# A change to a kernel

A Trainium2 kernel in Tile for eight cores. Each change is traced through the code before it is run; then its result is given, and at the end why.

## The inputs

From the reference program:

~~~python
kernel_name = 'mk_seq_postln_d1_jaxref_r8_5b0756'
~~~

The reference program's inputs, by name, type and shape, before any split over the cores:

~~~text
L0_attn_x: bfloat16 [32, 256, 128]
L0_attn_W_kv_down: bfloat16 [128, 128]
L0_attn_W_k_up: bfloat16 [128, 128]
L0_attn_W_v_up: bfloat16 [128, 128]
L0_attn_W_q: bfloat16 [128, 128]
L0_attn_W_q_rope: bfloat16 [128, 32]
L0_attn_W_k_rope: bfloat16 [128, 32]
L0_attn_W_o: bfloat16 [128, 128]
L0_ffn_Wg: bfloat16 [128, 8]
L0_ffn_Wu: bfloat16 [8, 128, 256]
L0_ffn_Wd: bfloat16 [8, 256, 128]
L0_ffn_W1: bfloat16 [128, 256]
L0_ffn_W2: bfloat16 [256, 128]
~~~

## The kernel

This version passes the check below.

~~~python
import math
from contextlib import ExitStack
import ml_dtypes
import numpy as np
import concourse.bass as bass
from concourse import mybir
AF = mybir.ActivationFunctionType
ALU = mybir.AluOpType
AX = mybir.AxisListType
BF = mybir.dt.bfloat16
F32 = mybir.dt.float32
ET = mybir.EngineType
PSUM = bass.MemoryType.PSUM
NB = 4
T = 256
D = 128
NH = 16
HD = 8
DR = 32
SCALE = 1.0 / math.sqrt(HD + DR)
EPS = 1e-5
def input_shard_spec():
    return {"L0_attn_x": (("core_a", "core_b", "hbm"), None, None)}
def _consts():
    inv = 1.0 / 10000.0 ** (np.arange(0, DR, 2, dtype=np.float32) / DR)
    fr = np.outer(np.arange(T, dtype=np.float32), inv).astype(np.float32)
    cos, sin = np.cos(fr).T, np.sin(fr).T
    tab = np.concatenate([cos, cos, -sin, sin] * 2, axis=0).astype(np.float32)
    p = np.arange(128)
    maskc = np.stack([((p % 64 >= 32) | ((p % 64) // 8 == j)) for j in range(4)], 1).astype(np.float32)
    f32 = np.concatenate([tab, maskc], axis=1)
    sel = np.zeros((128, 128), np.float32)
    for r in range(2):
        for m in range(32):
            for h in range(2):
                sel[64 * h + m, 64 * r + 32 + m] = sel[64 * h + 32 + m, 64 * r + 32 + m] = 1
    bf = np.concatenate([np.eye(128), sel, np.full((128, 128), 1.0 / 128)], axis=1).astype(ml_dtypes.bfloat16)
    return f32, bf
def kernel(tc, ins, outs):
    nc = tc.nc
    out = outs[0]
    x = ins["L0_attn_x"]
    V, A, PE, G = nc.vector, nc.scalar, nc.tensor, nc.gpsimd
    cf_np, cb_np = _consts()
    cf_d = nc.inline_tensor(cf_np, name="cf32")
    cb_d = nc.inline_tensor(cb_np, name="cbf16")
    dsc = nc.dram_tensor("cwscratch", [NB, 16, 128], BF)
    with ExitStack() as es:
        sb = es.enter_context(tc.tile_pool(name="sb", bufs=1))
        wk = es.enter_context(tc.tile_pool(name="wk", bufs=2))
        pS = es.enter_context(tc.tile_pool(name="pS", bufs=2, space=PSUM))
        pO = es.enter_context(tc.tile_pool(name="pO", bufs=1, space=PSUM))
        pM = es.enter_context(tc.tile_pool(name="pM", bufs=3, space=PSUM))
        def mtile(name):
            return pM.tile([128, 512], F32, name=name, tag="m")
        A.preload_act_table_set("natural_log_exp_and_others")
        xn = sb.tile([128, NB, 2, D], BF, name="xn")
        xs = sb.tile([128, NB, 2, D], BF, name="xs")
        xv = x.rearrange("b (p s) d -> p b s d", s=2)
        xnv = x.rearrange("b (s p) d -> p b s d", s=2)
        cb = sb.tile([128, 384], BF, name="cb")
        cf = sb.tile([128, 260], F32, name="cf")
        wkd = sb.tile([128, 128], BF, name="wkd")
        wup = sb.tile([128, 288], BF, name="wup")
        wq = sb.tile([128, 128], BF, name="wq")
        wqr = sb.tile([128, 32], BF, name="wqr")
        wo = sb.tile([128, 128], BF, name="wo")
        wgb = sb.tile([128, 8], BF, name="wgb")
        wu = sb.tile([128, 9, 256], BF, name="wu")
        wd = sb.tile([128, 9, 2, 128], BF, name="wd")
        nc.sync.dma_start(out=xn[:, 0], in_=xnv[:, 0])
        nc.scalar.dma_start(out=cb[:], in_=cb_d[:, :])
        nc.gpsimd.dma_start(out=wup[:, 0:128], in_=ins["L0_attn_W_k_up"][:, :])
        nc.sync.dma_start(out=wkd[:], in_=ins["L0_attn_W_kv_down"][:, :])
        nc.scalar.dma_start(out=wqr[:], in_=ins["L0_attn_W_q_rope"][:, :])
        nc.gpsimd.dma_start(out=wup[:, 256:288], in_=ins["L0_attn_W_k_rope"][:, :])
        nc.sync.dma_start(out=wq[:], in_=ins["L0_attn_W_q"][:, :])
        nc.scalar.dma_start(out=cf[:], in_=cf_d[:, :])
        nc.gpsimd.dma_start(out=wup[:, 128:256], in_=ins["L0_attn_W_v_up"][:, :])
        nc.sync.dma_start(out=xn[:, 1:4], in_=xnv[:, 1:4])
        nc.sync.dma_start(out=wo[:], in_=ins["L0_attn_W_o"][:, :])
        nc.sync.dma_start(out=wgb[:], in_=ins["L0_ffn_Wg"][:, :])
        nc.sync.dma_start(out=xs[:], in_=xv)
        nc.sync.dma_start(out=wu[:, 8, :], in_=ins["L0_ffn_W1"][:, :])
        nc.sync.dma_start(out=wd[:, 8], in_=ins["L0_ffn_W2"].rearrange("(a f) d -> f a d", f=128))
        nc.sync.dma_start(out=wu[:, 0:8, :], in_=ins["L0_ffn_Wu"].rearrange("e d f -> d e f"))
        nc.sync.dma_start(out=wd[:, 0:8], in_=ins["L0_ffn_Wd"].rearrange("e (a f) d -> f e a d", f=128))
        idb, sel, avg = cb[:, 0:128], cb[:, 128:256], cb[:, 256:384]
        tab, maskc = cf[:, 0:256], cf[:, 256:260]
        wqE = sb.tile([128, 2, 2, 64], BF, name="wqE")
        wkE = sb.tile([128, 2, 2, 64], BF, name="wkE")
        wt = sb.tile([128, 128], BF, name="wt")
        wv = sb.tile([128, 128], BF, name="wv")
        epsb = sb.tile([128, 1], F32, name="epsb")
        vaug = sb.tile([128, 8, NH, 9], BF, name="vaug")
        pwm = sb.tile([128, 2], F32, name="pwm")
        pwe = sb.tile([128, 16], F32, name="pwe")
        V.memset(wqE[:], 0.0)
        V.memset(wkE[:], 0.0)
        V.memset(epsb[:], EPS)
        V.memset(vaug[:, 0:2, :, 8:9], 1.0)
        G.memset(vaug[:, 2:8, :, 8:9], 1.0)
        G.memset(pwm[:], -0.5)
        G.memset(pwe[:], math.e)
        xT = sb.tile([128, NB, T], BF, name="xT")
        kT = sb.tile([128, NB, 2, T], BF, name="kT")
        qm = sb.tile([128, NB, 2, 4, T], BF, name="qm")
        at = sb.tile([128, NB, 2, NH, HD], BF, name="at")
        aT = sb.tile([128, NB, T], BF, name="aT")
        z = sb.tile([128, NB, 2, D], BF, name="z")
        zT = sb.tile([128, NB, T], BF, name="zT")
        cwb = sb.tile([128, NB, 8, 2, 128], BF, name="cwb")
        wg4 = sb.tile([128, 4, 8], BF, name="wg4")
        tr = sb.tile([128, NB, T], BF, name="tr")
        def xpose(b):
            px = mtile("px")
            pxb = px[:, 0:128].bitcast(BF)
            for s in range(2):
                PE.transpose(pxb[:, s * 128 : s * 128 + 128], xn[:, b, s, :], idb)
            V.tensor_copy(xT[:, b, :], pxb)
        def fold_a():
            pt = mtile("pt")
            ptb = pt[:, 0:64].bitcast(BF)
            PE.transpose(ptb, wkd[:], idb)
            wkdT = sb.tile([128, 128], BF, name="wkdT")
            V.tensor_copy(wkdT[:], ptb)
            V.tensor_copy(wqE[:, :, :, 0:32], wq[:].rearrange("p (g r c) -> p g r c", g=2, r=2))
            V.tensor_copy(wt[:, 0:32], wqr[:])
            V.tensor_copy(wt[:, 32:48], wqr[:, 16:32])
            V.tensor_copy(wt[:, 48:64], wqr[:, 0:16])
            return wkdT
        def fold_b(wkdT):
            pf = mtile("pf")
            PE.matmul(pf[:, 0:288], wkdT[:], wup[:], start=True, stop=True)
            A.copy(wt[:, 64:96], pf[:, 256:288])
            A.copy(wt[:, 96:112], pf[:, 272:288])
            A.copy(wt[:, 112:128], pf[:, 256:272])
            A.copy(wv[:], pf[:, 128:256])
            V.tensor_copy(wkE[:, :, :, 0:32], pf[:, 0:128].rearrange("p (g r c) -> p g r c", g=2, r=2))
        def gate_setup():
            pt = mtile("pt")
            ptb = pt[:, 0:64].bitcast(BF)
            PE.transpose(ptb, wo[:], idb)
            woT = sb.tile([128, 128], BF, name="woT")
            V.tensor_copy(woT[:], ptb)
            pg = mtile("pg")
            PE.matmul(pg[:, 0:8], avg, wgb[:], start=True, stop=True)
            wgc = sb.tile([128, 8], F32, name="wgc")
            V.tensor_tensor(wgc[:], wgb[:], pg[:, 0:8], op=ALU.subtract)
            V.tensor_copy(wg4[:, 0], wgc[:])
            V.tensor_tensor(wg4[:, 1], wgc[:], wg4[:, 0], op=ALU.subtract)
            pw = mtile("pw")
            PE.matmul(pw[:, 0:8], woT[:], wg4[:, 0], start=True, stop=False)
            PE.matmul(pw[:, 0:8], woT[:], wg4[:, 1], start=False, stop=True)
            V.tensor_copy(wg4[:, 2], pw[:, 0:8])
            V.tensor_tensor(wg4[:, 3], pw[:, 0:8], wg4[:, 2], op=ALU.subtract)
        def proj_t(b):
            ptt = mtile("ptt")
            PE.matmul(ptt[:, 0:256], wt[:], xT[:, b, :], start=True, stop=True)
            V.tensor_tensor(tr[:, b], ptt[:, 0:256], tab, op=ALU.mult)
        def proj_k(b):
            pk = pM.tile([128, 2, 256], F32, name="pk", tag="m")
            for g in range(2):
                PE.matmul(pk[:, g, :], wkE[:, g].rearrange("p r c -> p (r c)"), xT[:, b, :], start=True, stop=False)
                PE.matmul(pk[:, g, :], sel[64:128], tr[64:128, b], start=False, stop=True, tile_position=(64, 0))
            if b == 0:
                A.copy(kT[:, b], pk[:])
            else:
                V.tensor_copy(kT[:, b], pk[:])
        def proj_q(b):
            pq = pM.tile([128, 2, 256], F32, name="pq", tag="m")
            for g in range(2):
                PE.matmul(pq[:, g, :], wqE[:, g].rearrange("p r c -> p (r c)"), xT[:, b, :], start=True, stop=False)
                PE.matmul(pq[:, g, :], sel[0:64], tr[0:64, b], start=False, stop=True, tile_position=(0, 0))
            qT = wk.tile([128, 2, T], BF, name="qT")
            V.tensor_copy(qT[:], pq[:])
            for j in range(4):
                V.tensor_scalar(qm[:, b, :, j, :], qT[:], maskc[:, j : j + 1], None, op0=ALU.mult)
        def proj_v(b):
            pv = mtile("pv")
            for qt in range(2):
                PE.matmul(pv[:, qt * 128 : qt * 128 + 128], xT[:, b, qt * 128 : qt * 128 + 128], wv[:], start=True, stop=True)
            A.copy(vaug[:, 2 * b : 2 * b + 2, :, 0:8], pv[:, 0:256].rearrange("p (n h d) -> p n h d", n=2, h=NH))
        STEPS = [(b, g, kt, jp) for b in range(NB) for g in range(2) for (kt, jp) in ((0, 0), (0, 1), (1, 0))]
        prs = {}
        pos = {}
        def scores(i):
            b, g, kt, jp = STEPS[i]
            s = pS.tile([128, 2, 512], F32, name="s")
            for r in range(2):
                rs = slice(64 * r, 64 * r + 64)
                rhs = qm[rs, b, g, 2 * jp : 2 * jp + 2, :] if kt == 0 else qm[rs, b, g, :, 128:256]
                PE.matmul(s[:, r, :], kT[rs, b, g, kt * 128 : kt * 128 + 128], rhs, start=True, stop=True, tile_position=(64 * r, 0))
            pr = wk.tile([128, 2, 512], BF, name="pr", bufs=6)
            A.activation(pr[:], s[:], AF.Exp, scale=SCALE)
            if kt == 0:
                dv = pr[:].rearrange("p r (j q) -> p (r j) q", q=256)[:, :, 0:128]
            else:
                dv = pr[:].rearrange("p r (j q) -> p (r j) q", q=128)
            n = 4 if kt == 0 else 8
            G.affine_select(dv, dv, pattern=[[0, n], [1, 128]], compare_op=ALU.is_ge, fill=0.0, base=0, channel_multiplier=-1)
            prs[i] = pr
        def pv_mm(i):
            b, g, kt, jp = STEPS[i]
            pr = prs.pop(i)
            first = i % 6 == 0
            if first:
                pos[b] = pO.tile([128, 2, NH, 9], F32, name="po", tag="o", padded_shape=None) if False else pO.tile([128, 512], F32, name="po", tag="o")
            po = pos[b][:, 0:288].rearrange("p (a h c) -> p a h c", a=2, h=NH)
            for r in range(2):
                for jj in range(2 if kt == 0 else 4):
                    h = 8 * g + 4 * r + (2 * jp + jj if kt == 0 else jj)
                    if kt == 0:
                        for qt in (1, 0):
                            c = jj * 256 + qt * 128
                            PE.matmul(po[:, qt, h, :], pr[:, r, c : c + 128], vaug[:, 2 * b, h, :], start=first, stop=(qt == 0), skip_group_check=True)
                            first = False
                    else:
                        PE.matmul(po[:, 1, h, :], pr[:, r, jj * 128 : jj * 128 + 128], vaug[:, 2 * b + 1, h, :], start=False, stop=True, skip_group_check=True)
            if i % 6 == 5:
                rc = wk.tile([128, 2, NH, 1], F32, name="rc")
                V.reciprocal(rc[:], po[:, :, :, 8:9])
                V.tensor_tensor(at[:, b], po[:, :, :, 0:8], rc[:].to_broadcast([128, 2, NH, HD]), op=ALU.mult)
        def fin1(b):
            pa = mtile("pa")
            pab = pa[:, 0:128].bitcast(BF)
            for qt in range(2):
                PE.transpose(pab[:, qt * 128 : qt * 128 + 128], at[:, b, qt].rearrange("p h d -> p (h d)"), idb)
            V.tensor_copy(aT[:, b], pab)
        cws = {}
        def fin2(b, use_act):
            pw = mtile("pw")
            av = aT[:, b].rearrange("h (p s) -> h s p", s=2)
            xTv = xT[:, b].rearrange("h (p s) -> h s p", s=2)
            for s in range(2):
                PE.matmul(pw[:, s * 128 : s * 128 + 128], av[:, s, :], wo[:], start=True, stop=True)
            for s in range(2):
                lg = pw[:, 256 + s * 8 : 264 + s * 8]
                PE.matmul(lg, xTv[:, s, :], wg4[:, 0], start=True, stop=False)
                PE.matmul(lg, xTv[:, s, :], wg4[:, 1], start=False, stop=False)
                PE.matmul(lg, av[:, s, :], wg4[:, 2], start=False, stop=False)
                PE.matmul(lg, av[:, s, :], wg4[:, 3], start=False, stop=True)
            lg = pw[:, 256:272].rearrange("p (s e) -> p s e", s=2)
            u = wk.tile([128, 2, D], F32, name="u")
            V.tensor_tensor(u[:], pw[:, 0:256].rearrange("p (s d) -> p s d", s=2), xs[:, b], op=ALU.add)
            mx = wk.tile([128, 2, 8], F32, name="mx")
            for s in range(2):
                V.max(mx[:, s], lg[:, s])
            dl = wk.tile([128, 2, 8], F32, name="dl")
            mk = wk.tile([128, 2, 8], F32, name="mk")
            V.tensor_tensor(dl[:], lg, mx[:, :, 0:1].to_broadcast([128, 2, 8]), op=ALU.subtract)
            V.tensor_tensor(mk[:], lg, mx[:, :, 1:2].to_broadcast([128, 2, 8]), op=ALU.is_ge)
            st = wk.tile([128, 2, 6], F32, name="st")
            mv = wk.tile([128, 2, 2], F32, name="mv")
            for s in range(2):
                V.bn_stats(st[:, s], u[:, s])
                V.bn_aggr(mv[:, s], st[:, s])
            rs = wk.tile([128, 2, 1], F32, name="rs")
            if use_act:
                A.activation(rs[:], mv[:, :, 1:2], AF.Ln, bias=epsb[:])
                A.activation(rs[:], rs[:], AF.Exp, scale=-0.5)
            else:
                V.tensor_scalar(rs[:], mv[:, :, 1:2], EPS, None, op0=ALU.add)
                G.tensor_tensor(rs[:], rs[:], pwm[:].unsqueeze(2), op=ALU.pow)
            for s in range(2):
                V.tensor_scalar(z[:, b, s], u[:, s], mv[:, s, 0:1], rs[:, s, 0:1], op0=ALU.subtract, op1=ALU.mult)
            V.tensor_tensor(dl[:], dl[:], rs[:].to_broadcast([128, 2, 8]), op=ALU.mult)
            ex = wk.tile([128, 2, 8], F32, name="ex")
            if use_act:
                A.activation(ex[:], dl[:], AF.Exp)
            else:
                G.tensor_tensor(ex[:], pwe[:].rearrange("p (s e) -> p s e", s=2), dl[:], op=ALU.pow)
            V.tensor_tensor(ex[:], ex[:], mk[:], op=ALU.mult)
            sm = wk.tile([128, 2], F32, name="sm")
            V.reduce_sum(sm[:], ex[:], axis=AX.X)
            V.reciprocal(sm[:], sm[:])
            cw = wk.tile([128, 8, 2], BF, name="cw")
            V.tensor_tensor(cw[:].rearrange("p e s -> p s e"), ex[:], sm[:].unsqueeze(2).to_broadcast([128, 2, 8]), op=ALU.mult)
            cws[b] = cw
        def fin3(b):
            pz = mtile("pz")
            pzb = pz[:, 0:128].bitcast(BF)
            for s in range(2):
                PE.transpose(pzb[:, s * 128 : s * 128 + 128], z[:, b, s], idb)
            V.tensor_copy(zT[:, b], pzb)
        def fin4(b):
            pc = mtile("pc")
            pcb = pc[0:16, 0:64].bitcast(BF)
            PE.transpose(pcb, cws.pop(b)[:].rearrange("p e s -> p (e s)"), idb)
            cwT = wk.tile([16, 128], BF, name="cwT")
            V.tensor_copy(cwT[:], pcb)
            nc.sync.dma_start(out=dsc[b], in_=cwT[:])
            nc.sync.dma_start(out=cwb[:, b].rearrange("q e s p -> q (e s p)"), in_=dsc[b].flatten().unsqueeze(0).to_broadcast([128, 2048]))
        UNITS = []
        for pr_ in range(2):
            UNITS.append(("sh", pr_, None))
            for b in (2 * pr_, 2 * pr_ + 1):
                UNITS += [("ex", b, e) for e in range(0, 8, 2)]
        hts = {}
        pys = {}
        ev = sb.tile([128, NB, 8, 2 * D], BF, name="ev")
        yo = sb.tile([128, NB, 2, D], BF, name="yo")
        def up(i):
            kind, a, e = UNITS[i]
            pu = pS.tile([128, 2, 512], F32, name="s")
            h = wk.tile([128, 2, 512], BF, name="h", bufs=3)
            if kind == "sh":
                for ft in range(2):
                    PE.matmul(pu[:, ft, :], wu[:, 8, ft * 128 : ft * 128 + 128], zT[:, 2 * a : 2 * a + 2, :], start=True, stop=True)
                A.activation(h[:], pu[:], AF.Gelu)
            else:
                for k in range(2):
                    for ft in range(2):
                        PE.matmul(pu[:, k, ft * 256 : ft * 256 + 256], wu[:, e + k, ft * 128 : ft * 128 + 128], zT[:, a, :], start=True, stop=True)
                A.activation(h[:], pu[:], AF.Gelu)
                h2 = wk.tile([128, 2, 512], BF, name="h2", bufs=3)
                V.tensor_tensor(
                    h2[:].rearrange("f k (a t) -> f k a t", a=2),
                    h[:].rearrange("f k (a t) -> f k a t", a=2),
                    cwb[:, a, e : e + 2].rearrange("f k s p -> f k (s p)").unsqueeze(2).to_broadcast([128, 2, 2, 256]),
                    op=ALU.mult,
                )
                h = h2
            hts[i] = h
        def down(i):
            kind, a, e = UNITS[i]
            h = hts.pop(i)
            if kind == "sh":
                for b in (2 * a, 2 * a + 1):
                    pys[b] = pM.tile([128, 512], F32, name="py", tag="m") if b % 2 == 0 else pO.tile([128, 512], F32, name="po", tag="o")
                    for ft in range(2):
                        for s in range(2):
                            c = (b % 2) * 256 + s * 128
                            PE.matmul(pys[b][:, s * 128 : s * 128 + 128], h[:, ft, c : c + 128], wd[:, 8, ft, :], start=(ft == 0 and s == 0), stop=False, skip_group_check=True)
            else:
                for k in range(2):
                    for ft in range(2):
                        for s in range(2):
                            c = ft * 256 + s * 128
                            PE.matmul(pys[a][:, s * 128 : s * 128 + 128], h[:, k, c : c + 128], wd[:, e + k, ft, :], start=False, stop=(e + k == 7 and ft == 1), skip_group_check=True)
        def finish(b, cc):
            u2 = wk.tile([128, 2, D], F32, name="u2")
            V.tensor_tensor(u2[:], pys[b][:, 0:256].rearrange("p (s d) -> p s d", s=2), z[:, b], op=ALU.add)
            st = wk.tile([128, 2, 6], F32, name="st")
            mv = wk.tile([128, 2, 2], F32, name="mv")
            for s in range(2):
                V.bn_stats(st[:, s], u2[:, s])
                V.bn_aggr(mv[:, s], st[:, s])
            rs = wk.tile([128, 2, 1], F32, name="rs")
            if b == NB - 1:
                A.activation(rs[:], mv[:, :, 1:2], AF.Ln, bias=epsb[:])
                A.activation(rs[:], rs[:], AF.Exp, scale=-0.5)
            else:
                V.tensor_scalar(rs[:], mv[:, :, 1:2], EPS, None, op0=ALU.add)
                G.tensor_tensor(rs[:], rs[:], pwm[:].unsqueeze(2), op=ALU.pow)
            for s in range(2):
                V.tensor_scalar(yo[:, b, s], u2[:, s], mv[:, s, 0:1], rs[:, s, 0:1], op0=ALU.subtract, op1=ALU.mult)
            inc = cc.remote_dma_broadcast_einops(
                ev[:, b], yo[:, b].rearrange("p s d -> p (s d)"), remote_sem=cc.sems[b], repeat="R p c -> S p R c"
            )
            cc.wait_inc(cc.sems[b], inc, acquire=[ev[:, b]])
            ov = out.rearrange("(r b) (p s) d -> p b r (s d)", b=NB, s=2)[:, b]
            nc.sync.dma_start(out=ov[:, 0:4], in_=ev[:, b, 0:4])
            nc.scalar.dma_start(out=ov[:, 4:8], in_=ev[:, b, 4:8])
        with tc.collective(replica_groups=[list(range(8))], shared_outs=[ev[:]], sems=NB) as cc, tc.manual_schedule(engines={ET.PE}):
            xpose(0)
            wkdT = fold_a()
            fold_b(wkdT)
            proj_t(0)
            proj_k(0)
            proj_q(0)
            bg = {}
            def add(i, f, *a):
                bg.setdefault(i, []).append((f, a))
            add(0, proj_v, 0)
            for b in (1, 2, 3):
                add(0, xpose, b)
            add(1, gate_setup)
            for b in range(1, NB):
                o = 6 * (b - 1)
                add(o + 1, proj_t, b)
                add(o + 2, proj_k, b)
                add(o + 3, proj_q, b)
                add(o + 4, proj_v, b)
            for b in range(NB):
                o = 6 * (b + 1)
                add(o + 3, fin1, b)
                add(o + 4, fin2, b, b < NB - 1)
                add(o + 7, fin3, b)
                add(o + 9, fin4, b)
            NS = len(STEPS)
            NU = len(UNITS)
            LAG, MLAG = 3, 2
            for i in range(NS + NU + MLAG):
                if i < NS:
                    scores(i)
                elif i - NS < NU:
                    up(i - NS)
                if 0 <= i - LAG < NS:
                    pv_mm(i - LAG)
                for f, a in bg.pop(i, []):
                    f(*a)
                u = i - NS - MLAG
                if u >= 0:
                    down(u)
                    kind, a, e = UNITS[u]
                    if kind == "ex" and e == 6:
                        finish(a, cc)
            assert not bg
~~~

## The check

Each version is built for the chip and then run in the instruction-level simulator with its race detector on. The run must end, and the outputs must be finite and agree with the reference within bounds. A version can fail by a data race, a semaphore race, a deadlock, NaN or inf, wrong values, a read of memory that it has not written, or a refusal by the build. The simulator fills memory that was never written with NaN and refuses most reads of bytes that still belong to an earlier tile. Tile gives a tile its slot at its first write; tiles of one tag take their slots in the order in which the code first writes them, while other ready work may be reordered; a deadlock over slots is found when the kernel is built.

## Change 1, to the kernel above

~~~diff
--- before.py
+++ after.py
@@ -102,6 +102,10 @@
         G.memset(vaug[:, 2:8, :, 8:9], 1.0)
         G.memset(pwm[:], -0.5)
         G.memset(pwe[:], math.e)
+        rcp = sb.tile([128, NB, 2, NH], F32, name="rcp")
+        badi = sb.tile([1, NB], mybir.dt.int32, name="badi")
+        onec = sb.tile([128, 1], BF, name="onec")
+        G.memset(onec[:], 1.0)
         xT = sb.tile([128, NB, T], BF, name="xT")
         kT = sb.tile([128, NB, 2, T], BF, name="kT")
         qm = sb.tile([128, NB, 2, 4, T], BF, name="qm")
@@ -218,9 +222,9 @@
                     else:
                         PE.matmul(po[:, 1, h, :], pr[:, r, jj * 128 : jj * 128 + 128], vaug[:, 2 * b + 1, h, :], start=False, stop=True, skip_group_check=True)
             if i % 6 == 5:
-                rc = wk.tile([128, 2, NH, 1], F32, name="rc")
-                V.reciprocal(rc[:], po[:, :, :, 8:9])
-                V.tensor_tensor(at[:, b], po[:, :, :, 0:8], rc[:].to_broadcast([128, 2, NH, HD]), op=ALU.mult)
+                rc = rcp[:, b].unsqueeze(3)
+                V.reciprocal(rc, po[:, :, :, 8:9])
+                V.tensor_tensor(at[:, b], po[:, :, :, 0:8], rc.to_broadcast([128, 2, NH, HD]), op=ALU.mult)
         def fin1(b):
             pa = mtile("pa")
             pab = pa[:, 0:128].bitcast(BF)
@@ -291,11 +295,30 @@
             V.tensor_copy(cwT[:], pcb)
             nc.sync.dma_start(out=dsc[b], in_=cwT[:])
             nc.sync.dma_start(out=cwb[:, b].rearrange("q e s p -> q (e s p)"), in_=dsc[b].flatten().unsqueeze(0).to_broadcast([128, 2048]))
+        def check(b):
+            rv = rcp[:, b].rearrange("p a h -> p (a h)")
+            g1 = wk.tile([128, 32], F32, name="g1")
+            g2 = wk.tile([128, 32], F32, name="g2")
+            gs = wk.tile([128, 1], F32, name="gs")
+            gb = wk.tile([128, 1], BF, name="gb")
+            V.tensor_scalar(g1[:], rv, 1e-18, None, op0=ALU.is_gt)
+            V.scalar_tensor_tensor(g2[:], rv, 1e18, g1[:], op0=ALU.is_lt, op1=ALU.mult)
+            V.reduce_sum(gs[:], g2[:], axis=AX.X)
+            V.tensor_copy(gb[:], gs[:])
+            pb = mtile("pb")
+            PE.matmul(pb[0:1, 0:1], gb[:], onec[:], start=True, stop=True)
+            V.tensor_scalar(badi[:, b : b + 1], pb[0:1, 0:1], 4095.5, None, op0=ALU.is_lt)
+        def guard(b):
+            bad = nc.values_load(badi[:, b : b + 1], engines=[ET.Pool], min_val=0, max_val=1)
+            with tc.If(bad != 0, preferred_fallthrough_block=False):
+                G.memset(at[:, b], 0.0)
         UNITS = []
         for pr_ in range(2):
+            b = 2 * pr_
+            UNITS += [("ex", b, e) for e in range(0, 6, 2)]
             UNITS.append(("sh", pr_, None))
-            for b in (2 * pr_, 2 * pr_ + 1):
-                UNITS += [("ex", b, e) for e in range(0, 8, 2)]
+            UNITS.append(("ex", b, 6))
+            UNITS += [("ex", b + 1, e) for e in range(0, 8, 2)]
         hts = {}
         pys = {}
         ev = sb.tile([128, NB, 8, 2 * D], BF, name="ev")
@@ -303,17 +326,19 @@
         def up(i):
             kind, a, e = UNITS[i]
             pu = pS.tile([128, 2, 512], F32, name="s")
-            h = wk.tile([128, 2, 512], BF, name="h", bufs=3)
+            keep = hts.get(i)
             if kind == "sh":
+                h = keep if keep is not None else wk.tile([128, 2, 512], BF, name="h", bufs=3)
                 for ft in range(2):
                     PE.matmul(pu[:, ft, :], wu[:, 8, ft * 128 : ft * 128 + 128], zT[:, 2 * a : 2 * a + 2, :], start=True, stop=True)
                 A.activation(h[:], pu[:], AF.Gelu)
             else:
+                h = wk.tile([128, 2, 512], BF, name="h", bufs=3)
                 for k in range(2):
                     for ft in range(2):
                         PE.matmul(pu[:, k, ft * 256 : ft * 256 + 256], wu[:, e + k, ft * 128 : ft * 128 + 128], zT[:, a, :], start=True, stop=True)
                 A.activation(h[:], pu[:], AF.Gelu)
-                h2 = wk.tile([128, 2, 512], BF, name="h2", bufs=3)
+                h2 = keep if keep is not None else wk.tile([128, 2, 512], BF, name="h2", bufs=3)
                 V.tensor_tensor(
                     h2[:].rearrange("f k (a t) -> f k a t", a=2),
                     h[:].rearrange("f k (a t) -> f k a t", a=2),
@@ -322,22 +347,30 @@
                 )
                 h = h2
             hts[i] = h
+        def get_py(b):
+            if b in pys:
+                return False
+            pys[b] = pM.tile([128, 512], F32, name="py", tag="m") if b % 2 == 0 else pO.tile([128, 512], F32, name="po", tag="o")
+            return True
         def down(i):
             kind, a, e = UNITS[i]
             h = hts.pop(i)
             if kind == "sh":
                 for b in (2 * a, 2 * a + 1):
-                    pys[b] = pM.tile([128, 512], F32, name="py", tag="m") if b % 2 == 0 else pO.tile([128, 512], F32, name="po", tag="o")
+                    first = get_py(b)
                     for ft in range(2):
                         for s in range(2):
                             c = (b % 2) * 256 + s * 128
-                            PE.matmul(pys[b][:, s * 128 : s * 128 + 128], h[:, ft, c : c + 128], wd[:, 8, ft, :], start=(ft == 0 and s == 0), stop=False, skip_group_check=True)
-            else:
+                            PE.matmul(pys[b][:, s * 128 : s * 128 + 128], h[:, ft, c : c + 128], wd[:, 8, ft, :], start=first, stop=False, skip_group_check=True)
+                            first = False
+            else:
+                first = get_py(a)
                 for k in range(2):
                     for ft in range(2):
                         for s in range(2):
                             c = ft * 256 + s * 128
-                            PE.matmul(pys[a][:, s * 128 : s * 128 + 128], h[:, k, c : c + 128], wd[:, e + k, ft, :], start=False, stop=(e + k == 7 and ft == 1), skip_group_check=True)
+                            PE.matmul(pys[a][:, s * 128 : s * 128 + 128], h[:, k, c : c + 128], wd[:, e + k, ft, :], start=first, stop=(e + k == 7 and ft == 1), skip_group_check=True)
+                            first = False
         def finish(b, cc):
             u2 = wk.tile([128, 2, D], F32, name="u2")
             V.tensor_tensor(u2[:], pys[b][:, 0:256].rearrange("p (s d) -> p s d", s=2), z[:, b], op=ALU.add)
@@ -384,13 +417,14 @@
                 add(o + 4, proj_v, b)
             for b in range(NB):
                 o = 6 * (b + 1)
-                add(o + 3, fin1, b)
-                add(o + 4, fin2, b, b < NB - 1)
-                add(o + 7, fin3, b)
-                add(o + 9, fin4, b)
+                add(o + 5, guard, b)
+                add(o + 6, fin1, b)
+                add(o + 7, fin2, b, b < 1)
+                add(o + 9, fin3, b)
+                add(o + 10, fin4, b)
             NS = len(STEPS)
             NU = len(UNITS)
-            LAG, MLAG = 3, 2
+            LAG, MLAG, GUARD = 3, 2, 3
             for i in range(NS + NU + MLAG):
                 if i < NS:
                     scores(i)
@@ -398,6 +432,8 @@
                     up(i - NS)
                 if 0 <= i - LAG < NS:
                     pv_mm(i - LAG)
+                    if (i - LAG) % 6 == 5:
+                        check((i - LAG) // 6)
                 for f, a in bg.pop(i, []):
                     f(*a)
                 u = i - NS - MLAG
~~~

### Trace

1. The hunks, in order.
- New `sb` tiles: `rcp` (512 B), `badi` (int32, one partition), and `onec` with a Pool memset.
- `pv_mm`: `rc` becomes a view of `rcp[:, b]`.
- New `check` uses `wk` tags g1, g2, gs and gb, plus one pM tile of tag "m". New `guard` holds a register load, a `tc.If` and a Pool memset of `at[:, b]`.
- `UNITS`: "sh" moves after three "ex" units.
- `up`: a `keep` lookup. `down`: `get_py` and moved start flags.
- The background schedule shifts, `use_act` becomes `b < 1`, and `GUARD` is added.
- The loop calls `check` when a batch's last `pv_mm` is done.

2. Iterations by hand. `NS=24`, `NU=18`, `LAG=3`, `MLAG=2`.
- The last step of batch b is 6b+5, so `check(b)` is at 8, 14, 20, 26.
- With `o=6(b+1)`: guard at 11, 17, 23, 29; fin1 at 12, 18, 24, 30; fin2 at 13, 19, 25, 31; fin3 at 15, 21, 27, 33; fin4 at 16, 22, 28, 34.
- The loop ends at 43, so `assert not bg` holds.

3. Is `rcp` written before `check` reads it? `V.reciprocal(rc, po[:, :, :, 8:9])` covers all 2x16 entries of batch b, and `check((i - LAG) // 6)` is called after that `pv_mm`. Each batch has its own part and nothing rewrites it. The shapes are [128,2,16,1] on both sides, and the broadcast to [128,2,16,8] is as before. Closed by that reciprocal.

4. Are the operands of `check` legal, and what number results? g1 is 1 where the reciprocal exceeds 1e-18; g2 multiplies by the test below 1e18. `V.reduce_sum(gs[:], g2[:]` sums 32 ones in fp32 and `gb` holds 32, exact in bf16. The matmul has stationary [128,1] and moving [128,1], giving [1,1]; the sum is 128 x 32 = 4096, exact in fp32. `4095.5 ... is_lt` then gives 0, written as int32 to SBUF partition 0. Only one operand comes from PSUM, and by VectorE. `onec` is filled by `G.memset(onec[:], 1.0)` before any use.

The denominators are sums of exponentials through the ones column of `vaug`, each query keeping at least its own key. For normal scores their reciprocals lie far inside the bounds, so `bad` is 0 in every batch.

5. Does the conditional write race with its neighbours? `at[:, b]` is written by VectorE in `pv_mm`, maybe by Pool at iteration 11+6b, and read by `PE.transpose(... at[:, b, qt]` one iteration later. All accesses go through a Tile tile, so the write, the conditional write and the read are tracked. A bf16 memset in SBUF is legal on Pool.

The register load names only `ET.Pool`, and the block holds only a Pool instruction, so no other engine needs the value. How the builder treats `preferred_fallthrough_block`, or an If inside `tc.collective` and `manual_schedule`, is not in the printed lines; the Trainium skill does not say.

6. Can Pool block on the guard in a cycle? For b=0, `badi` needs the check matmul of iteration 8, which needs `pv_mm(5)` and so the `affine_select` of step 5, earlier than the guard. The selects for steps 12 onward can follow it. On PE, fixed in code order, fin1(0) at 12 waits for the guard, which depends only on PE work up to iteration 8. For b=3: check at 26, guard at 29, fin1 at 30. Every dependence points backward in code order.

7. Do the units read their inputs late enough? The new order is ex b0 e0,2,4; sh0; ex b0 e6; ex b1 x4; then the same for pair 1.
- Up(0) at 24 needs zT and `cwb` of b0: fin3 at 15, fin4 at 16.
- sh0 is unit 3 at iteration 27 and needs zT[0:2]: b1 at 21.
- Unit 5 (b1) at 29 needs fin4 at 22.
- Unit 9 (b2) at 33 needs fin3 at 27 and fin4 at 28.
- sh1 is unit 12 at 36 and needs b3's fin3 at 33.
- Unit 14 (b3) at 38 needs fin4 at 34.
Nothing is read before its writer in the code.

8. Are the accumulation groups still right? For b0, `down(0)` at 26 has `get_py(0)` return True, so the first matmul alone has start=True. The PSUM page of the Trainium skill says such a matmul clears the bits of the whole bank, and that later flagless matmuls overwrite where a bit is clear and add where it is set. So columns 128:256 are overwritten first and then summed. sh0's `down` at 29 finds `pys[0]` present and adds, while for b1 it opens the bank with start=True. Ex b1 then adds. For pair 1, py2 opens at 35 and py3 at 38.

`finish(0)` follows unit 4 at 30, after sh0; finish(1) follows unit 8 at 34, finish(2) unit 13 at 39, finish(3) unit 17 at 43. Each sum is complete.

9. Does a PSUM slot hold PE in a cycle? pO has one slot. po of b3 is first written at 21 and last read at 26; py1 comes at 29 and is read at 34; py3 comes at 38. That order is clean.

Tag "m" has three slots. py0 lives from 26 to 30, and after it come pz(2) at 27, pc(2) at 28, pa(3) at 30. If slots rotated strictly, pa(3) would want py0's slot before `down(4)` on PE. The language describes allocation from a free pool, however, and the base placed pc(2), pa(3) and pw(3) between its `down(0)` and `finish(0)` without a cycle. pz and pc are drained by VectorE copies that need no later PE work, so a slot is free for pa(3). py2, from 35 to 39, meets no further "m" tile except itself.

10. Do the `wk` tags stay safe? `hts.get(i)` is None on every call, since each unit goes up once, so fresh tiles are used. The shared `h` of sh0 lives from 27 to 29; two more h tiles, at 28 and 29, fit three buffers. h2 is held for two iterations, at most three at once. `cw` lives from 13+6b to 16+6b, one at a time. The g tags have two buffers and are used once per six iterations.

11. `use_act` is false for b=1, 2, 3, which takes `G.tensor_tensor(... op=ALU.pow)` on `pwm` and `pwe`, both filled at the start. All operands are in SBUF and fp32, and batch 3 had taken this path. The mathematics matches Ln/Exp. `pow` of e by a nonpositive `dl` is finite.

12. Weighing. The reordered shared unit, the start flags, the slots and the guard's arithmetic all close, and no certain fault was found. The riskiest new access is Pool's conditional `G.memset(at[:, b], 0.0)` between VectorE's write and PE's transpose; it closes on tracked accesses to `at` and on `add(o + 5, guard, b)` before `add(o + 6, fin1, b)`. What remains is whether the builder accepts the If inside the collective. The forecast is a pass.

Verdict before the run: it passes the check (chance of passing: 71 in 100).

### Result

The version passed the check.

## Why change 1 passed

A near version read memory that it had not written, or went out of bounds:

~~~text
concourse.bass_interp.WorkerFailure: Worker process crashed during simulation: 1 (exit code 1), 2 (exit code 1), 3 (exit code 1), 4 (exit code 1), 5 (exit code 1), 6 (exit code 1), 7 (exit code 1), 8 (exit code 1)
Worker 1 raised RuntimeError: Attempt to read data for sbuf tensor zT_164 (id: 35) accessed memory that's partially uninitialized
(The other workers' errors are in this exception's `raised`, and on stderr.)
~~~

From that version to this one:

~~~diff
--- before.py
+++ after.py
@@ -315,7 +315,9 @@
         UNITS = []
         for pr_ in range(2):
+            b = 2 * pr_
+            UNITS += [("ex", b, e) for e in range(0, 6, 2)]
             UNITS.append(("sh", pr_, None))
-            for b in (2 * pr_, 2 * pr_ + 1):
-                UNITS += [("ex", b, e) for e in range(0, 8, 2)]
+            UNITS.append(("ex", b, 6))
+            UNITS += [("ex", b + 1, e) for e in range(0, 8, 2)]
         hts = {}
         pys = {}
@@ -346,21 +348,28 @@
                 h = h2
             hts[i] = h
-        def down(i, redo=False):
+        def get_py(b):
+            if b in pys:
+                return False
+            pys[b] = pM.tile([128, 512], F32, name="py", tag="m") if b % 2 == 0 else pO.tile([128, 512], F32, name="po", tag="o")
+            return True
+        def down(i):
             kind, a, e = UNITS[i]
             h = hts.pop(i)
             if kind == "sh":
                 for b in (2 * a, 2 * a + 1):
-                    if not redo:
-                        pys[b] = pM.tile([128, 512], F32, name="py", tag="m") if b % 2 == 0 else pO.tile([128, 512], F32, name="po", tag="o")
+                    first = get_py(b)
                     for ft in range(2):
                         for s in range(2):
                             c = (b % 2) * 256 + s * 128
-                            PE.matmul(pys[b][:, s * 128 : s * 128 + 128], h[:, ft, c : c + 128], wd[:, 8, ft, :], start=(ft == 0 and s == 0), stop=False, skip_group_check=True)
-            else:
+                            PE.matmul(pys[b][:, s * 128 : s * 128 + 128], h[:, ft, c : c + 128], wd[:, 8, ft, :], start=first, stop=False, skip_group_check=True)
+                            first = False
+            else:
+                first = get_py(a)
                 for k in range(2):
                     for ft in range(2):
                         for s in range(2):
                             c = ft * 256 + s * 128
-                            PE.matmul(pys[a][:, s * 128 : s * 128 + 128], h[:, k, c : c + 128], wd[:, e + k, ft, :], start=False, stop=(e + k == 7 and ft == 1), skip_group_check=True)
+                            PE.matmul(pys[a][:, s * 128 : s * 128 + 128], h[:, k, c : c + 128], wd[:, e + k, ft, :], start=first, stop=(e + k == 7 and ft == 1), skip_group_check=True)
+                            first = False
         def finish(b, cc):
             u2 = wk.tile([128, 2, D], F32, name="u2")
~~~

The place most likely to break is the shared unit of the second pair, which reads `zT[:, 2 * a : 2 * a + 2, :]`, that is batches 2 and 3. In the loop `up(i - NS)` runs before `bg.pop(i, [])`, and `add(o + 9, fin3, b)` writes `zT[:, 3]` at iteration 24 + 9 = 33.

The near version put "sh" first in each pair. Its second shared unit was number 9, so `up(9)` ran at 24 + 9 = 33, ahead of `fin3(3)` in the same iteration. The message names `zT_164` as "partially uninitialized", which fits: batch 2 was written at 27, batch 3 not yet. The message gives no instruction, but the diff between the versions leaves the `add` lines alone, and every other unit of the near version runs after the `fin3` of each batch it reads, so the reader is this matmul.

Now `UNITS += [("ex", b, e) for e in range(0, 6, 2)]` precedes `UNITS.append(("sh", pr_, None))`. The shared unit is number 12, at 36, three iterations after the write. The original kernel kept "sh" first but ran `fin3(3)` at 31.

The move needs `first = get_py(b)`: the first matmul in each bank carries the start flag, whichever unit comes first. The PSUM page's rule supports this, since a flagged matmul clears the whole bank's bits.

The deciding rule, write before read in code order, comes from the code and the message.

On a chip. No chip run of this version is shown, and a pass in the simulator leaves that open.

The trace in hindsight. The forecast was right. Step 7 decided it: "sh1 is unit 12 at 36 and needs b3's fin3 at 33" recounts correctly, and step 8 closes the start flags. 

Step 9 rests partly on a free pool and on precedent: the original kernel's `pc(2)`, `pa(3)` and `pw(3)` do fall between `down(0)` at 26 and `finish(0)` at 30. Steps 5 and 12 left open whether the builder takes an If inside `tc.collective`; the pass settles that for this build, along with the slot doubt. The arm that zeroes `at[:, b]` is likely not run, since step 4 gives `bad` as 0. Step 12 ranks the guard as riskiest, while the near version failed at the shared unit.

To carry over. When finishing stages are delayed against a fixed list of units, recompute the iteration of each unit that reads several batches against the last batch's writer, counting which call comes first within an equal iteration. If units are reordered to fit, check that the start flag moves to the new first matmul of each bank.
